# A change to a kernel

A Trainium2 kernel in raw Bass. Each change is traced through the code before it is run; then its result is given, and at the end why.

## The inputs

The reference program's inputs, by name, type and shape:

~~~text
x: float32 [1, 512, 512]
ctx_1024: float32 [1, 8192, 512]
itok_BxS_0_4095: int32 [1, 512]
itok_BxS2_1_4095: int32 [1, 8192]
L0_xattn_W_q: float32 [512, 512]
L0_xattn_b_q: float32 [512]
L0_xattn_W_kv: float32 [512, 1024]
L0_xattn_b_kv: float32 [1024]
L0_xattn_W_o: float32 [512, 512]
L0_xattn_b_o: float32 [512]
L0_attn_w_qkv: float32 [512, 1536]
L0_attn_w_o: float32 [512, 512]
L0_attn_log_scale: float32 [16]
L0_ffn_router_w: float32 [32, 512]
L0_ffn_router_bias: float32 [32]
L0_ffn_gate_w: float32 [32, 128, 512]
L0_ffn_up_w: float32 [32, 128, 512]
L0_ffn_down_w: float32 [32, 512, 128]
L0_ffn_sgate_w: float32 [512, 512]
L0_ffn_sup_w: float32 [512, 512]
L0_ffn_sdown_w: float32 [512, 512]
~~~

## The kernel

This version passes the check below. Parts that the changes do not touch are left out, as marked.

~~~python
import math
from contextlib import ExitStack
import concourse.bass as bass
from concourse import mybir
F32 = mybir.dt.float32
F32R = mybir.dt.float32r
BF16 = mybir.dt.bfloat16
I32 = mybir.dt.int32
ALU = mybir.AluOpType
ACT = mybir.ActivationFunctionType
AX = mybir.AxisListType.X
T = 512
D = 512
NCH = 16
NE = 36
# ... lines 16 to 56 left out
            FIRST_KEYS = s_ + 12
SECOND_KEYS = 12 * 8 * NCH + 2
# ... lines 59 to 78 stand in the diff
SLOTS_1 = 2048
PAIRS = 32
NXS = 6
NO = 4
SLOT = list(range(11)) + [0, 1, 2, 3, 4, 5, 6] + [7, 8, 9, 10, 0, 1, 2, 3, 4, 7, 8, 9, 10, 0, 1, 2]
def slot_use(n):
# ... lines 85 to 91 stand in the diff
    return range(2 if i < PAIRS - 1 else 1)
def build(nc, A, out):
    with ExitStack() as top:
        program(nc, A, out, top)
def program(nc, A, out, top):
    def sem(name):
        return top.enter_context(nc.semaphore(name))
# ... lines 99 to 103 left out
    def load(queue, to, of):
        to, of = (a.bitcast(F32) if a.dtype == F32R else a for a in (to, of))
        return queue.dma_start(to, of)
    pe, act, dve, pool, sp = nc.tensor, nc.scalar, nc.vector, nc.gpsimd, nc.sync
# ... lines 108 to 113 left out
    tscr = nc.dram_tensor("tscr", (2 * SLOTS_1, 1), I32, kind="Internal").ap()
    PS = top.enter_context(nc.psum_tensor("PS", [128, 8, 512], F32))
    base, sbp = stack()
    ident = sbp("ident", [128, 128])
    cst = sbp("cst", [128, 48])
    ones = sbp("ones", [128, 32])
    X = sbp("X", [128, 4, 512])
# ... lines 121 to 130 left out
    R = [sbr(f"R{i}", [128, 4, 512], F32R) for i in range(4)]
# ... lines 132 to 135 left out
    W0 = [W0_[:, i, :, :] for i in range(2)]
    o3 = sbc("o3", [128, 512])
# ... lines 138 to 165 left out
    vt = [qe[:, i, :].rearrange("p (j n) -> p j n", j=4) for i in range(3)]
# ... lines 167 to 175 left out
    v_in = [sem(f"v_in{i}") for i in range(3)]
# ... lines 177 to 297 left out
        for qt in range(4):
# ... lines 299 to 565 left out
        for i, part in enumerate((0, 1, 0)):
# ... lines 567 to 578 left out
        for row, part in ((0, 0), (32, 0), (64, 1)):
# ... lines 580 to 651 left out
    P = [sb2(f"P{i}", [128, 4, 512]) for i in range(4)]
# ... lines 653 to 659 left out
    O, DEN = PS[:, 6, :], PS[:, 7, :]
    wo_f = acc[1][0]
    rest_in, qw_in = sem("rest_in"), sem("qw_in")
    qk_made, pv_made, o_made, den_made = sem("qk_made"), sem("pv_made"), sem("o_made"), sem("den_made")
    exp_done, o_taken, oT_high, wo_high, sincos = (sem("exp_done"), sem("o_taken"), sem("oT_high"), sem("wo_high"),
# ... lines 665 to 670 left out
    def scores_done(s):
        return 2 * s + 2
    def second_pe():
# ... lines 674 to 676 left out
        for p in range(STEPS):
# ... lines 678 to 685 left out
            if p > 2:
                pe.wait_ge(exp_done, p - 2)
            for i in range(2):
                hd = 2 * pr + i
                ins = pe.matmul(PS[:, 2 * b + i, :], kp[n % 3][0:97, hd, j * 128:(j + 1) * 128], Qs(4 * hd + g),
                                start=True, stop=True)
# ... lines 692 to 723 stand in the diff
            for hd in range(4):
                ins = pe.matmul(PS[32 * hd:32 * hd + 32, 7, :], ones[:, :], acc[g % 2][i][:, hd, :],
                                start=False, stop=i == 1)
        ins.then_inc(den_made, 1)
    def second_act():
# ... lines 729 to 732 left out
        for p in range(STEPS):
# ... lines 734 to 738 left out
            act.activation(P[s % 4][:, 2 * pr:2 * pr + 2, :], PS[:, 2 * b:2 * b + 2, :], ACT.Exp,
                           scale=SCALE).then_inc(exp_done, 1)
# ... lines 741 to 744 left out
                act.activation(cs2[:, 0, :, :], cs2[:, 1, :, :], ACT.Abs).then_inc(sincos, 1)
# ... lines 746 to 757 stand in the diff
        act.wait_ge(o_made, g + 1)
        if g > 1:
            act.wait_ge(oT_low, g - 1)
        act.copy(on[g % 2][:, :], O).then_inc(o_taken, 1)
# ... lines 762 to 764 left out
    def second_dve():
# ... lines 766 to 768 left out
        dve.wait_ge(v_out, 16 * NCH)
# ... lines 770 to 776 stand in the diff
                    low_output(z // 64 - 1)
    def add_up(s):
        g, kt = s // 64, s % 64
        if on_pe(kt):
            return
        nth = kt - kt // 8
# ... lines 783 to 845 left out
    def second_sp():
# ... lines 847 to 851 left out
        load(sp, n2[:, :], A["c_pos"].to_broadcast([128, 512])).then_inc(rest_in, 16)
        load(sp, wo_f[:, :, :], A["wo_x"].rearrange("(k p) n -> p k n", p=128)).then_inc(rest_in, 16)
        load(sp, bo[:, :], A["b_o"].to_broadcast([128, 512])).then_inc(rest_in, 16)
        for p in range(STEPS):
            if p == 2 * 200 + 1:
# ... lines 857 to 863 stand in the diff
                        sp.wait_ge(qk_made, 8 * (n + 1))
                        load_k(n + 3)
                        sp.wait_ge(pv_made, 4 * (n + 1))
# ... lines 867 to 878 left out
    last_, sbe = stack()
    first_pair = sbe("first_pair", [128, 3072])
    rounded, sbr = stack()
    ws = [[sbr(f"w{p_}{x_}", [128, 4, 512], F32R) for p_ in "qk"] for x_ in "hl"]
    rounded.close()
# ... lines 884 to 896 stand in the diff
    qk = [sbq(f"qk{i}", [128, 4, 512]) for i in range(2)]
# ... lines 898 to 904 stand in the diff
    rt = [sbq(f"rt{i}", [128, 512]) for i in range(2)]
    P2 = [xT] + [sbq(f"P2{i}", [128, 4, 512]) for i in (1, 2)]
    PT = [sbq(f"PT{j}", [128, 4, 512 - 128 * j]) for j in range(4)]
    at_ = sbq("at", [128, 4, 512])
    wh, wl = ws[0] + [R[2]], ws[1] + [R[3]]
    vw_in, router_in = sem("vw_in"), sem("router_in")
    blank = sem("blank")
    outs, xT1_made, side_made, scored, pv2_made = (sem("outs"), sem("xT1_made"), sem("side_made"), sem("scored"),
                                                   sem("pv2_made"))
    xT2_made = sem("xT2_made")
    early_high, roots, xT1_high = (sem("early_high"), sem("roots"),
# ... lines 916 to 923 stand in the diff
    w_lows, split3 = sem("w_lows"), sem("split3")
    pair_in = [sem(f"pair_in{i}") for i in range(11)]
    slot_of = [first_pair[:, :], Wp[:, 0, :], Wp[:, 1, :], Wp[:, 2, :],
# ... lines 927 to 935 stand in the diff
        return [(qt, off, j) for qt, off in TILES[u % 3] for j in range(qt + 1)][2 * half:2 * half + 2]
# ... lines 937 to 974 left out
    def out_products(qt, o, parts, first, last):
        for k in parts:
            for i, (a_, b_) in enumerate(((0, 2), (0, 3), (1, 2))):
# ... lines 978 to 986 stand in the diff
                ins = pe.transpose(PS[:, 4 + t, c * 128:(c + 1) * 128], xn2[:, t, c * 128:(c + 1) * 128], ident[:, :])
            ins.then_inc(made, 1)
# ... lines 989 to 1000 stand in the diff
                project(part, g)
        for u in range(12):
# ... lines 1003 to 1011 left out
                weigh_group(u // 3 - 1)
# ... lines 1013 to 1036 stand in the diff
        for n in range(12):
            k, i = n // 3, n % 3
            if part < 2:
# ... lines 1040 to 1045 left out
    def scores(u, hp):
        g = u // 3
        if u % 3 == 0 and hp == 0:
            pe.wait_ge(rotated, 8 * g + 8)
        if u == 0 and hp == 0:
# ... lines 1051 to 1063 stand in the diff
            pe.wait_ge(raised, 2 * u + 2)
        for n, (qt, off, j) in enumerate(blocks(u, half)):
# ... lines 1066 to 1086 left out
        for qt in range(4):
            ins = pe.transpose(PS[:, side_bank(k), qt * 128:(qt + 1) * 128], recx[:, qt * 128:(qt + 1) * 128], ident[:, :])
        ins.then_inc(side_made, 1)
    def split_high(made, high):
        for t in range(4):
            act.wait_ge(made, t + 1)
            act.copy(R[0][:, :, t * 128:(t + 1) * 128],
# ... lines 1094 to 1108 stand in the diff
        split_high(xT1_made, xT1_high)
# ... lines 1110 to 1116 stand in the diff
        for u in range(12):
            raise_scores(u, 0)
# ... lines 1119 to 1149 left out
        for hd in (2 * hp, 2 * hp + 1):
# ... lines 1151 to 1159 left out
        qt, off, j = blocks(u, 0)[1]
# ... lines 1161 to 1172 left out
        for qt in range(4):
# ... lines 1174 to 1182 left out
        for qt in range(4):
            dve.tensor_scalar(xn2[:, qt, :], X[:, qt, :], mv[:, qt, 0:1], rstd[:, qt:qt + 1],
                              ALU.subtract, ALU.mult).then_inc(norms, 1)
    def split_low(high, low):
        for t in range(4):
            cols = slice(t * 128, (t + 1) * 128)
            dve.wait_ge(high, t + 1)
            dve.tensor_tensor(R[1][:, :, cols], PS[:, 4 + t, :].rearrange("p (c n) -> p c n", c=4),
                              R[0][:, :, cols].bitcast(F32), ALU.subtract).then_inc(low, 1)
    def third_dve():
        dve.wait_ge(den_made, 4)
        dve.reciprocal(rec3[:, :], DEN).then_inc(o3_done, 1)
# ... lines 1195 to 1205 stand in the diff
        for g in range(4):
            for part in range(2):
                rotate(part, g)
# ... lines 1209 to 1244 left out
        for qt, off in TILES[u % 3]:
# ... lines 1246 to 1250 left out
        for n, (qt, off, j) in enumerate(blocks(u, half)):
# ... lines 1252 to 1258 left out
    def weighted(g):
# ... lines 1260 to 1265 left out
        dve.tensor_copy(recx[:, :].rearrange("p (h o) -> p h o", o=32),
                        den[:, c].rearrange("p (h o) -> p h o", o=1).to_broadcast([128, 16, 32])).then_inc(shares, 1)
# ... lines 1268 to 1284 stand in the diff
        pool.wait_ge(side_made, SIDE["project", 2, 3] + 1)
        pool.wait_ge(qw_in, 48)
        for k in range(4):
            pool.tensor_copy(R[2][:, k, :], W0[0][:, k, :]).then_inc(wo2_high, 1)
            pool.wait_ge(wo2_high, k + 1)
            pool.tensor_tensor(R[3][:, k, :], W0[0][:, k, :], R[2][:, k, :].bitcast(F32), ALU.subtract).then_inc(w_lows, 1)
        for g in range(3):
            pool.wait_ge(at_done, g + 1)
            pool.tensor_copy(R[0][:, g, :], at_[:, g, :]).then_inc(split3, 1)
            pool.wait_ge(split3, 2 * g + 1)
            pool.tensor_tensor(R[1][:, g, :], at_[:, g, :], R[0][:, g, :].bitcast(F32), ALU.subtract).then_inc(split3, 1)
    def third_sp():
        sp.wait_ge(den_made, 4)
        load(sp, at_[:, :, :], wqkv[:, :, 1024:1536]).then_inc(vw_in, 16)
# ... lines 1299 to 1307 stand in the diff
        sp.wait_ge(side_made, SIDE["project", 1, 3] + 1)
        for n in range(1, 4):
# ... lines 1310 to 1317 stand in the diff
    third_pool()
    third_sp()
    third.close()
    fourth, sbm = stack()
    lg = sbm("lg", [128, 4, 32])
    m8 = sbm("m8", [128, 4, 8])
    sel8 = sbm("sel8", [128, 4, 8])
    M = sbm("M", [128, 4, 32])
    Mb = sbm("Mb", [128, 4, 32], BF16)
# ... lines 1327 to 1383 stand in the diff
        pe.wait_ge(h_made, e + 1)
# ... lines 1385 to 1396 stand in the diff
                          start=t == 0, stop=t == to)
# ... lines 1398 to 1407 left out
    def pair_products(i):
        n = load_of(i)
# ... lines 1410 to 1416 stand in the diff
                                gate_up(n, b, k), start=k == 0, stop=k == 3)
# ... lines 1418 to 1432 stand in the diff
        ins.then_inc(out_made, 1)
    def fourth_pe():
        pe.wait_ge(router_in, 80)
        for t in range(4):
            pe.wait_ge((xT2_act, xT2_dve)[t % 2], t // 2 + 1)
            for k in range(4):
# ... lines 1439 to 1456 stand in the diff
            if i < PAIRS:
                pair_products(i)
            if 0 < i <= PAIRS:
# ... lines 1460 to 1465 stand in the diff
        act.wait_ge(choice, 15)
# ... lines 1467 to 1473 stand in the diff
            act.activation(sgs[:, :], PS[:, SHARED[e][0], :], ACT.Silu).then_inc(silu_done, 1)
# ... lines 1475 to 1483 stand in the diff
                r = 64 * len(halves(z))
                act.wait_ge(out_made, z + 1)
# ... lines 1486 to 1491 stand in the diff
        dve.memset(sel8[:, :, 4:8], 3.0e38).then_inc(choice, 1)
        dve.memset(tiles[0][:, 0:32], 0.0)
        dve.memset(tiles[1][:, 0:32], 0.0).then_inc(choice, 1)
        dve.wait_ge(routed, 1)
        dve.wait_ge(router_in, 80)
# ... lines 1497 to 1509 left out
    def give_slots():
# ... lines 1511 to 1529 left out
        dve.tensor_tensor(over[:, :, :], over[:, :, :], of_tokens(gap[:, :]), ALU.mult).then_inc(choice, 1)
        dve.wait_ge(choice, 27)
        dve.tensor_tensor(place[:, :, :], place[:, :, :], over[:, :, :], ALU.subtract).then_inc(choice, 1)
        dve.wait_ge(choice, 28)
        for t in range(4):
# ... lines 1535 to 1547 stand in the diff
        dve.tensor_reduce(owner[:, :], c3, AX, ALU.add).then_inc(shares4, 1)
        dve.wait_ge(shares4, 2)
        dve.tensor_scalar(w_expert[:, :], owner[:, :], 31.0, None, ALU.min).then_inc(shares4, 1)
    def weigh_choices():
# ... lines 1552 to 1568 left out
        dve.wait_ge(shares4, 9)
        dve.tensor_scalar(wsum[:, :], wsum[:, :], 1e-12, None, ALU.max).then_inc(shares4, 1)
        dve.wait_ge(shares4, 10)
        dve.reciprocal(wsum[:, :], wsum[:, :]).then_inc(shares4, 1)
        dve.wait_ge(shares4, 11)
# ... lines 1574 to 1602 stand in the diff
            if i + 1 < PAIRS:
# ... lines 1604 to 1610 stand in the diff
                                  ALU.mult).then_inc(h_made, 1)
            if i:
                z = i - 1
                r = 64 * len(halves(z))
                dve.wait_ge(h_turned, z + 1)
# ... lines 1616 to 1630 stand in the diff
        pool.indirect_dma_start(xs[i % NXS][:, :], None, xscr, bass.IndirectOffsetOnAxis(ap=whose_x[:, i:i + 1], axis=0),
                                bounds_check=511, oob_is_err=False).then_inc(xs_in[i % NXS], 16)
    def store_outputs(i):
        r = 64 * len(halves(i))
        pool.wait_ge(o_done, i + 1)
        pool.indirect_dma_start(oscr, bass.IndirectOffsetOnAxis(ap=whose[0:r, i:i + 1], axis=0), O[i % NO][0:r, :], None,
                                bounds_check=2047, oob_is_err=False).then_inc(o_out[i % NO], 16)
    def fourth_pool():
        pool.wait_ge(xT2_act, 2)
        pool.wait_ge(xT2_dve, 2)
# ... lines 1641 to 1656 stand in the diff
            if i + NXS < PAIRS:
# ... lines 1658 to 1660 left out
    def load_further(n, b):
        k = 2 * (n - 18) + b
        e = sp.value_load(w_expert[0:1, k:k + 1], min_val=0, max_val=31)
        load(sp, weights(n, b), A["w_e"][bass.ds(e, 1)].rearrange("e p n -> (e p) n")).then_inc(pair_in[SLOT[n]], 16)
# ... lines 1665 to 1680 stand in the diff
                load_pair(n)
# ... lines 1682 to 1687 stand in the diff
        for t in range(4):
# ... lines 1689 to 1695 stand in the diff
    fourth_act()
# ... lines 1697 to 1703 left out
def kernel(**inputs):
# ... lines 1705 to 1708 left out
    I = {k: np.asarray(v) for k, v in inputs.items()}
    f = np.float32
    ar = {}
# ... lines 1712 to 1722 left out
    cols = np.concatenate([perm, 512 + perm, 1024 + np.arange(512)])
# ... lines 1724 to 1731 left out
    cst = np.zeros((128, 48), f)
# ... lines 1733 to 1743 left out
    ar["c_ident"] = np.eye(128, dtype=f)
    sel = np.zeros((9, 256), f)
    sel[p // 16, p] = 1.0
# ... lines 1747 to 1754 stand in the diff
    ar["c_mask"] = np.concatenate([below, below.T], axis=1)
    ar["router_w"] = np.ascontiguousarray(I["L0_ffn_router_w"].T)
    ar["router_b"] = I["L0_ffn_router_bias"].reshape(1, 32)
# ... lines 1758 to 1761 left out
    w_e = np.empty((NE, 128, 1536), f)
# ... lines 1763 to 1767 left out
    feed, A = {}, {}
    for name, a in ar.items():
        a = np.ascontiguousarray(a)
        feed["in_" + name] = a
        A[name] = nc.dram_tensor("in_" + name, a.shape, _mybir.dt.from_np(a.dtype), kind="ExternalInput").ap()
# ... lines 1773 to 1776 left out
~~~

## The check

Each version is built for the chip and then run in the instruction-level simulator with its race detector on. The run must end, and the outputs must be finite and agree with the reference within bounds. A version can fail by a data race, a semaphore race, a deadlock, NaN or inf, wrong values, a read of memory that it has not written, or a refusal by the build. The simulator fills memory that was never written with NaN and refuses most reads of bytes that still belong to an earlier tile.

## Change 1, to the kernel above

~~~diff
--- before.py
+++ after.py
@@ -59,20 +59,29 @@
 UNIT_SLOTS = 12 * len(UNITS)
 SLOTS = max(*SCORES_2, *MAXIMA, SECOND_KEYS) + 1
 STEPS = 2 * 4 * 4 * NCH
-VALUES, VALUES_END = {}, []
-turn_, queue_ = 0, []
+VALUES, queue_, due_ = {}, [], 0
+def on_pe(kt):
+    return kt % 8 == 7
+def pieces_of(z):
+    kt = z % 64
+    pieces = [(z, q, True) for q in ((None,) if kt in (0, 63) else range(2))]
+    if on_pe(kt):
+        pieces += [(z, q, False) for q in ((None,) if kt == 7 else range(2))]
+    return pieces
+def last_piece(piece):
+    return piece == pieces_of(piece[0])[-1]
+def value_tiles(pieces):
+    return [z for z, q, own in pieces if own and q != 0]
 for p_ in range(STEPS):
     VALUES[p_] = []
     if p_ % 2:
-        queue_.append(p_ // 2)
+        queue_ += pieces_of(p_ // 2)
     if p_ % 3 == 2:
-        turn_ += 1
-        for _ in range(1 + (turn_ % 2 == 0)):
-            if len(queue_) > 2:
-                VALUES[p_].append(queue_.pop(0))
+        due_ = min(due_ + 27, 34)
+        while due_ >= 8 and len(queue_) > 3 + p_ % 2 and 2 * queue_[0][0] + 4 <= p_:
+            VALUES[p_].append(queue_.pop(0))
+            due_ -= 8 * (2 if VALUES[p_][-1][1] is None else 1)
 VALUES_END = queue_
-def on_pe(kt):
-    return kt % 8 == 7
 def sums_done(z):
     g, kt = z // 64, z % 64
     return 56 * g + kt - kt // 8 + (not on_pe(kt))
@@ -85,7 +94,7 @@
     before = [k for k in range(n) if SLOT[k] == SLOT[n]]
     return len(before), before[-1] if before else None
 def landed(n):
-    return sum(16 if k < 18 or k == 33 else 32 for k in range(n + 1) if SLOT[k] == SLOT[n] )
+    return sum(16 if k < 18 else 32 for k in range(n + 1) if SLOT[k] == SLOT[n])
 def freed_by(n):
     return slot_use(n)[1]
 def halves(i):
@@ -692,32 +701,36 @@
             ins.then_inc(qk_made, 1)
             if p in (5, 7, 9):
                 maxima_rows(p // 2 - 1)
-            for z in VALUES[p]:
-                weigh_values(z)
+            for piece in VALUES[p]:
+                weigh_values(*piece)
+            for z in value_tiles(VALUES[p]):
                 if z >= 64 and z % 64 == 1:
                     denominators(z // 64 - 1)
-        for z in VALUES_END:
-            weigh_values(z)
+        for piece in VALUES_END:
+            weigh_values(*piece)
         denominators(3)
-    def weigh_values(z):
+    def weigh_values(z, q, own):
         n, j, g, kt = z // 4, z % 4, z // 64, z % 64
-        if j == 0:
-            pe.wait_ge(v_in[n % 3], 16 * (n // 3 + 1))
-        pe.wait_ge(exp_done, scores_done(z))
-        if kt == 0 and g:
-            pe.wait_ge(o_taken, g)
-        for hd in range(4):
-            ins = pe.matmul(PS[32 * hd:32 * hd + 32, 6, :], vt[n % 3][:, j, 32 * hd:32 * hd + 32], P[z % 4][:, hd, :],
-                            start=kt == 0, stop=kt == 63)
-        if kt == 63:
-            ins.then_inc(o_made, 1)
-        if on_pe(kt):
+        cols = slice(0, 512) if q is None else slice(256 * q, 256 * q + 256)
+        if own:
+            if j == 0:
+                pe.wait_ge(v_in[n % 3], 16 * (n // 3 + 1))
+            pe.wait_ge(exp_done, scores_done(z))
+            if kt == 0 and g:
+                pe.wait_ge(o_taken, g)
+            for hd in range(4):
+                ins = pe.matmul(PS[32 * hd:32 * hd + 32, 6, cols], vt[n % 3][:, j, 32 * hd:32 * hd + 32],
+                                P[z % 4][:, hd, cols], start=kt == 0, stop=kt == 63)
+            if kt == 63:
+                ins.then_inc(o_made, 1)
+        else:
             if kt == 7 and g:
                 pe.wait_ge(o_scaled, 2 * g - 1)
             for hd in range(4):
-                ins = pe.matmul(PS[32 * hd:32 * hd + 32, 7, :], ones[:, :], P[z % 4][:, hd, :],
+                ins = pe.matmul(PS[32 * hd:32 * hd + 32, 7, cols], ones[:, :], P[z % 4][:, hd, cols],
                                 start=kt == 7, stop=False)
-        ins.then_inc(pv_made, 1)
+        if last_piece((z, q, own)):
+            ins.then_inc(pv_made, 1)
     def denominators(g):
         pe.wait_ge(summed, 56 * (g + 1))
         for i in range(2):
@@ -746,12 +759,12 @@
             if p == 17:
                 act.wait_ge(rest_in, 48)
                 act.copy(R[2][:, :, :], wo_f[:, :, :]).then_inc(wo_high, 1)
-            for z in VALUES[p]:
+            for z in value_tiles(VALUES[p]):
                 if z % 64 == 63:
                     take_output(z // 64)
                 if z >= 64 and z % 64 == 6:
                     split_output(z // 64 - 1)
-        for z in VALUES_END:
+        for z in value_tiles(VALUES_END):
             if z % 64 == 63:
                 take_output(z // 64)
     def take_output(g):
@@ -770,7 +783,7 @@
         for p in range(STEPS):
             if p % 2:
                 add_up(p // 2)
-            for z in VALUES[p]:
+            for z in value_tiles(VALUES[p]):
                 if z >= 64 and z % 64 == 2:
                     scale_output(z // 64 - 1)
                 if z >= 64 and z % 64 == 6:
@@ -857,7 +870,7 @@
                 sp.wait_ge(den_made, 3)
                 for i in range(2):
                     load(sp, W0[i][:, :, :], wqkv[:, :, i * 512:(i + 1) * 512]).then_inc(qw_in, 16)
-            for z in VALUES[p]:
+            for z in value_tiles(VALUES[p]):
                 if z % 4 == 3:
                     n = z // 4
                     if n + 3 < NB:
@@ -884,13 +897,12 @@
     Wp = sbe("Wp", [128, 3, 3072])
     rw = sbe("rw", [128, 4, 32])
     rb = sbe("rb", [128, 32])
-    rows = sbe("rows", [128, 102])
+    rows = sbe("rows", [128, 230])
     tri = sbe("tri", [128, 128])
     V2 = sbe("V2", [128, 4, 512])
-    nobody = sbe("nobody", [128, PAIRS], I32)
     tri_b = sbe("tri_b", [128, 128], BF16)
     ones_b = sbe("ones_b", [128, 128], BF16)
-    token = sbe("token", [128, 16], I32)
+    token = sbe("token", [128, 16])
     xT = sbe("xT", [128, 4, 512])
     third, sbq = stack()
     xn2 = V2
@@ -898,7 +910,7 @@
     swp = [sbq(f"swp{i}", [128, 512]) for i in range(2)]
     idr = sbq("idr", [128, 128], F32R)
     mask = sbq("mask", [128, 256])
-    mkr = sbq("mkr", [128, 128], F32R)
+    mkr = sbq("mkr", [128, 384], F32R)
     nmx = sbq("nmx", [128, 64])
     den = sbq("den", [128, 64])
     recx = sbq("recx", [128, 512])
@@ -916,8 +928,7 @@
                                                   sem("xT1_high"))
     vw_high, side_act, raised, at_high = sem("vw_high"), sem("side_act"), sem("raised"), sem("at_high")
     wo2_high, xT2_act = sem("wo2_high"), sem("xT2_act")
-    o3_done, qw_low, norms, xT1_low, rotated = (sem("o3_done"), sem("qw_low"), sem("norms"), sem("xT1_low"),
-                                                sem("rotated"))
+    o3_done, norms, xT1_low, rotated = sem("o3_done"), sem("norms"), sem("xT1_low"), sem("rotated")
     shifts, side_dve, shares, at_done, at_low = (sem("shifts"), sem("side_dve"), sem("shares"), sem("at_done"),
                                                  sem("at_low"))
     xT2_dve = sem("xT2_dve")
@@ -927,9 +938,9 @@
                cs2[:, :, :, :].rearrange("p a b c -> p (a b c)")[:, 0:3072]]
     def load_pair(n):
         e = 32 + 2 * n if n < 2 else 2 * (n - 2)
-        i = SLOT[n]
-        load(sp, slot_of[i].rearrange("p (e n) -> p e n", e=2),
-             A["w_e"][e:e + 2].rearrange("e p n -> p e n")).then_inc(pair_in[i], 16)
+        i, many = SLOT[n], 1 if n == 1 else 2
+        load(sp, slot_of[i].rearrange("p (e n) -> p e n", e=2)[:, 0:many, :],
+             A["w_e"][e:e + many].rearrange("e p n -> p e n")).then_inc(pair_in[i], 16)
     ROWS = [slice(32 * hd, 32 * hd + 32) for hd in range(4)]
     TILES = (((3, 0),), ((2, 0),), ((1, 0), (0, 256)))
     def blocks(u, half):
@@ -978,9 +989,10 @@
                 ins = pe.matmul(o, R[a_][:, k, qt * 128:(qt + 1) * 128], R[b_][:, k, :],
                                 start=first and k == parts[0] and i == 0, stop=last and k == parts[-1] and i == 2)
         return ins
-    def turn_input(nth, made, spare):
-        for _ in range(18):
+    def keep_busy(n, spare):
+        for _ in range(n):
             pe.matmul(PS[:, spare, :], R[3][:, 0, 0:128], R[3][:, 0, :], start=True, stop=True)
+    def turn_input(nth, made):
         for t in range(4):
             pe.wait_ge(norms, 17 * nth + 14 + t)
             for c in range(4):
@@ -989,12 +1001,15 @@
     def third_pe():
         pe.wait_ge(oT_low, 3)
         pe.wait_ge(wo_low, 1)
-        for qt in range(4):
+        for qt in range(3):
             out_products(qt, PS[:, qt, :], (0, 1, 2), True, False)
         pe.wait_ge(o3_done, 3)
-        for qt in range(4):
+        for qt in range(3):
             out_products(qt, PS[:, qt, :], (3,), False, True).then_inc(outs, 1)
-        turn_input(0, xT1_made, 4)
+        out_products(3, PS[:, 3, :], (0, 1, 2, 3), True, True).then_inc(outs, 1)
+        keep_busy(13, 4)
+        turn_input(0, xT1_made)
+        keep_busy(6, 2)
         pe.wait_ge(xT1_low, 4)
         for g in range(4):
             for part in range(2):
@@ -1013,24 +1028,26 @@
             if u:
                 turn_over(u - 1, 0)
         turn_over(10, 1)
+        pe.wait_ge(split3, 6)
+        pe.wait_ge(w_lows, 16)
+        pe.wait_ge(raised, 23)
+        out_products(0, PS[:, 2, :], (0, 1, 2), True, False)
         turn_over(11, 0)
         turn_over(11, 1)
+        out_products(1, PS[:, 3, :], (0, 1, 2), True, False)
         weigh_group(3)
-        pe.wait_ge(split3, 6)
-        pe.wait_ge(w_lows, 12)
         pe.wait_ge(raised, 24)
-        for qt in range(4):
-            out_products(qt, PS[:, 2 + qt, :], (0, 1, 2), True, False)
+        out_products(2, PS[:, 4, :], (0, 1, 2), True, False)
         pe.wait_ge(at_low, 1)
-        for qt in range(4):
+        for qt in range(3):
             out_products(qt, PS[:, 2 + qt, :], (3,), False, True).then_inc(outs, 1)
-        turn_input(1, xT2_made, 0)
+        out_products(3, PS[:, 5, :], (0, 1, 2, 3), True, True).then_inc(outs, 1)
+        keep_busy(13, 0)
+        turn_input(1, xT2_made)
     def project(part, u):
         k_ = SIDE["project", part, u]
-        if part == 0 and u == 0:
-            pe.wait_ge(qw_low, 1)
-        if part and (part, u) in ((1, 0), (2, 0)):
-            pe.wait_ge(w_lows, 4 * part)
+        if u == 0:
+            pe.wait_ge(w_lows, 4 * part + 4)
         if k_ > 2:
             side_emptied(pe, k_ - 3)
         cols = slice(u * 128, (u + 1) * 128)
@@ -1051,13 +1068,22 @@
             pe.wait_ge(vw_high, 3)
         if u:
             pe.wait_ge(raised, 2 * (u - 1) + hp + 1)
-        for qt, off in TILES[u % 3]:
+        if u % 3 == 2:
+            for hd in (2 * hp, 2 * hp + 1):
+                pe.matmul(PS[:, 2 + hd, 0:384], idr[:, :], mkr[:, :], start=True, stop=False)
+            for qt, off in TILES[2]:
+                w = 128 * (qt + 1)
+                for hd in (2 * hp, 2 * hp + 1):
+                    ins = pe.matmul(PS[:, 2 + hd, off:off + w], qk[0][ROWS[hd], g, qt * 128:(qt + 1) * 128],
+                                    qk[1][ROWS[hd], g, 0:w], start=False, stop=qt == 0)
+        else:
+            (qt, off), = TILES[u % 3]
             w = 128 * (qt + 1)
             for hd in (2 * hp, 2 * hp + 1):
                 pe.matmul(PS[:, 2 + hd, off:off + w], qk[0][ROWS[hd], g, qt * 128:(qt + 1) * 128],
                           qk[1][ROWS[hd], g, 0:w], start=True, stop=False)
             for hd in (2 * hp, 2 * hp + 1):
-                ins = pe.matmul(PS[:, 2 + hd, off + w - 128:off + w], idr[:, :], mkr[:, :], start=False, stop=True)
+                ins = pe.matmul(PS[:, 2 + hd, off + w - 128:off + w], idr[:, :], mkr[:, 128:256], start=False, stop=True)
         ins.then_inc(scored, 1)
     def turn_over(u, half):
         if half == 0:
@@ -1094,15 +1120,15 @@
                      PS[:, 4 + t, :].rearrange("p (c n) -> p c n", c=4)).then_inc(high, 1)
     def third_act():
         act.wait_ge(den_made, 4)
+        act.wait_ge(qw_in, 32)
+        act.copy(wh[0][:, :, :], W0[0][:, :, :]).then_inc(early_high, 1)
+        act.copy(wh[1][:, :, :], W0[1][:, :, :]).then_inc(early_high, 1)
+        act.wait_ge(o3_done, 2)
+        act.activation(R[0][:, 3, :], o3[:, :], ACT.Identity, bias=cst[:, 19:20]).then_inc(early_high, 1)
         act.wait_ge(steps2, 33)
         act.wait_ge(sincos, 1)
         act.activation(cs2[:, 1, :, :], cs2[:, 1, :, :], ACT.Sin, scale=cst[:, 20:21]).then_inc(sincos, 1)
         act.activation(cs2[:, 0, :, :], cs2[:, 0, :, :], ACT.Sin, scale=-1.0, bias=hpi[:, 0:1]).then_inc(sincos, 1)
-        act.wait_ge(o3_done, 2)
-        act.activation(R[0][:, 3, :], o3[:, :], ACT.Identity, bias=cst[:, 19:20]).then_inc(early_high, 1)
-        act.wait_ge(qw_in, 32)
-        act.copy(wh[0][:, :, :], W0[0][:, :, :]).then_inc(early_high, 1)
-        act.copy(wh[1][:, :, :], W0[1][:, :, :]).then_inc(early_high, 1)
         act.activation(dmy[:, 0:1], epst[:, 0:1], ACT.Sqrt)
         act.wait_ge(norms, 12)
         act.activation(rstd[:, :], mv[:, :, 1], ACT.Sqrt, bias=epst[:, 0:1]).then_inc(roots, 1)
@@ -1110,7 +1136,9 @@
         act.wait_ge(vw_in, 32)
         act.copy(wh[2][:, :, :], at_[:, :, :]).then_inc(vw_high, 1)
         act.copy(idr[:, :], ident[:, :]).then_inc(vw_high, 1)
-        act.copy(mkr[:, :], mask[:, 0:128]).then_inc(vw_high, 1)
+        act.mul(mkr[:, 0:128], mask[:, 0:128], 0.0)
+        act.copy(mkr[:, 128:256], mask[:, 0:128])
+        act.copy(mkr[:, 256:384], mask[:, 0:128]).then_inc(vw_high, 1)
         for g in range(4):
             for part in range(2):
                 take_projection(part, g)
@@ -1195,11 +1223,9 @@
         dve.wait_ge(o3_done, 1)
         dve.wait_ge(o_taken, 4)
         dve.tensor_tensor(o3[:, :], o3[:, :], rec3[:, :], ALU.mult).then_inc(o3_done, 1)
-        dve.wait_ge(early_high, 1)
+        dve.wait_ge(early_high, 3)
         dve.scalar_tensor_tensor(R[1][:, 3, :], o3[:, :], cst[:, 19:20], R[0][:, 3, :].bitcast(F32),
                                  ALU.add, ALU.subtract).then_inc(o3_done, 1)
-        dve.wait_ge(early_high, 2)
-        dve.tensor_tensor(wl[0][:, :, :], W0[0][:, :, :], wh[0][:, :, :].bitcast(F32), ALU.subtract).then_inc(qw_low, 1)
         dve.wait_ge(x_bias, 4)
         norm_input(0, 0)
         split_low(xT1_high, xT1_low)
@@ -1268,17 +1294,17 @@
         side_emptied(dve, SIDE["share", g])
         dve.wait_ge(pv2_made, g + 1)
         if g == 0:
-            dve.wait_ge(w_lows, 8)
+            dve.wait_ge(w_lows, 12)
         dve.tensor_tensor(at_[:, g, :], PS[:, 7, :], rt[g % 2][:, :], ALU.mult).then_inc(at_done, 1)
     def third_pool():
         pool.wait_ge(den_made, 4)
-        pool.memset(nobody[:, :], 1 << 20).then_inc(blank, 1)
         pool.memset(ones_b[:, :], 1.0).then_inc(blank, 1)
+        for i in range(2):
+            pool.wait_ge(early_high, i + 1)
+            for k in range(4):
+                pool.tensor_tensor(wl[i][:, k, :], W0[i][:, k, :], wh[i][:, k, :].bitcast(F32), ALU.subtract).then_inc(w_lows, 1)
         pool.wait_ge(router_in, 80)
         pool.tensor_copy(tri_b[:, :], tri[:, :]).then_inc(blank, 1)
-        pool.wait_ge(early_high, 3)
-        for k in range(4):
-            pool.tensor_tensor(wl[1][:, k, :], W0[1][:, k, :], wh[1][:, k, :].bitcast(F32), ALU.subtract).then_inc(w_lows, 1)
         pool.wait_ge(vw_high, 1)
         for k in range(4):
             pool.tensor_tensor(wl[2][:, k, :], at_[:, k, :], wh[2][:, k, :].bitcast(F32), ALU.subtract).then_inc(w_lows, 1)
@@ -1299,9 +1325,9 @@
         load(sp, mask[:, :], A["c_mask"]).then_inc(vw_in, 16)
         load(sp, rw[:, :, :], A["router_w"].rearrange("(k p) n -> p k n", p=128)).then_inc(router_in, 16)
         load(sp, rb[:, :], A["router_b"].to_broadcast([128, 32])).then_inc(router_in, 16)
-        sp.wait_ge(qw_low, 1)
+        sp.wait_ge(w_lows, 4)
         load(sp, W0[0][:, :, :], A["w_o"].rearrange("(k p) n -> p k n", p=128)).then_inc(qw_in, 16)
-        load(sp, rows[:, :], A["c_rows"].to_broadcast([128, 102])).then_inc(router_in, 16)
+        load(sp, rows[:, :], A["c_rows"].to_broadcast([128, 230])).then_inc(router_in, 16)
         load(sp, tri[:, :], A["c_tri"]).then_inc(router_in, 16)
         load(sp, token[:, :], A["c_token"]).then_inc(router_in, 16)
         load_pair(0)
@@ -1310,8 +1336,6 @@
             load_pair(n)
         sp.wait_ge(rotated, 32)
         load_pair(4)
-        sp.wait_ge(blank, 1)
-        load(sp, tscr.rearrange("(p i) o -> p (i o)", i=PAIRS), nobody[:, :]).then_inc(vw_in, 16)
     third_pe()
     third_act()
     third_dve()
@@ -1327,57 +1351,71 @@
     shift4 = sbm("shift4", [128, 4])
     exps = sbm("exps", [128, 4, 32])
     total = sbm("total", [128, 4])
-    over = sbm("over", [128, 4, 32])
+    over = M
     place = sbm("place", [128, 4, 32])
-    gap = sbm("gap", [128, 32])
-    steps = sbm("steps", [128, 32, 7])
+    gap = nobody = sbm("gap", [128, 32])
     tiles = [sbm(f"tiles{i}", [128, 64]) for i in range(2)]
     a8 = sbm("a8", [128, 4, 8])
     at_slot = sbm("at_slot", [128, 4, 4], I32)
-    row = sbm("row", [128, 4, 4], I32)
+    low = sbm("low", [128, 4, 4], I32)
+    lowf = sbm("lowf", [128, 16])
+    highf = sbm("highf", [128, 16])
     whose = sbm("whose", [128, PAIRS], I32)
     whose_x = sbm("whose_x", [128, PAIRS], I32)
     owner = sbm("owner", [128, 31])
     w_expert = sbm("w_expert", [128, 31], I32)
-    cmp_ = sbm("cmp", [128, 992])
+    cmp_ = sbm("cmp", [128, 1024])
+    steps = cmp_[:, 0:224].rearrange("p (e s) -> p e s", e=32)
+    diag = cmp_[:, :].rearrange("p (n m) -> p n m", n=8)
     wj = sbm("wj", [128, 4, 4])
     wsum = sbm("wsum", [128, 4])
     hs = [sbm(f"hs{i}", [128, 512]) for i in range(2)]
+    in_pair = hs[1][:, :].rearrange("p (c n) -> p c n", c=16)
     sgs = sbm("sgs", [128, 512])
     xs = [sbm(f"xs{i}", [128, 512]) for i in range(NXS)]
     xsT = [sbm(f"xsT{i}", [128, 4, 128]) for i in range(2)]
     sg = [sbm(f"sg{i}", [128, 128]) for i in range(2)]
     h = [sbm(f"h{i}", [128, 128]) for i in range(2)]
     hT = [sbm(f"hT{i}", [128, 128]) for i in range(2)]
-    O = [sbm(f"O{i}", [128, 512]) for i in range(NO)]
+    O_ = sbm("O_", [128, NO, 512])
+    O = [O_[:, i, :] for i in range(NO)]
+    in_row = O_[:, :, :].rearrange("p i n -> p (i n)").rearrange("p (c n) -> p c n", c=16)
     Wq = sbm("Wq", [128, 3, 3072])
     slot_of += [plain[:, 3072 * i:3072 * (i + 1)] for i in range(2)]
     slot_of += [W0_[:, :, :, :].rearrange("p a b c -> p (a b c)")[:, 0:3072]]
     slot_of += [Wq[:, i, :] for i in range(3)]
     G = plain[:, :].rearrange("p (t j d) -> p t j d", t=4, j=4)
     first_rows, gap_rows, tile_rows, step_rows = rows[:, 0:32], rows[:, 32:64], rows[:, 64:95], rows[:, 95:102]
+    numbers = rows[:, 102:230]
+    table = PS[:, 7, 256:256 + PAIRS]
     def weights(n, b):
         return slot_of[SLOT[n]][:, 1536 * b:1536 * (b + 1)]
     def gate_up(n, b, k):
         return weights(n, b)[:, 0:1024].rearrange("p (u k n) -> p u k n", u=2, k=4)[:, :, k, :]
     def load_of(i):
         return 2 + i
-    x_kept, table_made, table_in, x_out = sem("x_kept"), sem("table_made"), sem("table_in"), sem("x_out")
+    x_kept, x_out = sem("x_kept"), sem("x_out")
     xs_in = [sem(f"xs_in{i}") for i in range(NXS)]
     o_out = [sem(f"o_out{i}") for i in range(NO)]
     g_in = [sem(f"g_in{t}") for t in range(4)]
     routed, ranks, shared_out = sem("routed"), sem("ranks"), sem("shared_out")
+    table_made, weighed = sem("table_made"), sem("weighed")
     xs_turned, gu_made, h_turned, out_made = sem("xs_turned"), sem("gu_made"), sem("h_turned"), sem("out_made")
-    exps_done, silu_done, o_done = sem("exps_done"), sem("silu_done"), sem("o_done")
-    choice, shares4 = sem("choice"), sem("shares4")
+    exps_done, silu_done, o_done, diag_done = sem("exps_done"), sem("silu_done"), sem("o_done"), sem("diag_done")
+    choice, shares4, listed = sem("choice"), sem("shares4"), sem("listed")
     xsT_done, h_made, hT_done, x_done = sem("xsT_done"), sem("h_made"), sem("hT_done"), sem("x_done")
-    SHARED = ((4, 5), (2, 3), (4, 5), (4, 5))
+    SHARED = ((4, 5), (2, 3), (4, 5), (4, 6))
+    SHARED_IN = ((0, 0), (0, 1), (1, 0), (33, 1))
+    LAST = (0, 1, 5, 7)
     def shared_products(e):
+        pe.wait_ge(pair_in[SLOT[SHARED_IN[e][0]]], landed(SHARED_IN[e][0]))
         for i in range(2):
             for k in range(4):
                 if e == 0 and i == 0 and k == 2:
                     rank_choices()
-                ins = pe.matmul(PS[:, SHARED[e][i], :], weights(e // 2, e % 2)[:, i * 512 + k * 128:i * 512 + (k + 1) * 128],
+                if e == 1 and i == 1 and k == 1:
+                    fill_table()
+                ins = pe.matmul(PS[:, SHARED[e][i], :], weights(*SHARED_IN[e])[:, i * 512 + k * 128:i * 512 + (k + 1) * 128],
                                 xT[:, k, :], start=k == 0, stop=k == 3)
             ins.then_inc(gu_made, 1)
     def shared_down(e):
@@ -1385,12 +1423,33 @@
         for t in range(4):
             if e == 0 and t == 2:
                 pe.wait_ge(h_made, 2)
-            ins = pe.matmul(PS[:, t, :], hs[e % 2][:, t * 128:(t + 1) * 128], weights(e // 2, e % 2)[:, 1024:1536],
-                            start=e == 0, stop=e == 3)
+            ins = pe.matmul(PS[:, t, :], hs[e % 2][:, t * 128:(t + 1) * 128], weights(*SHARED_IN[e])[:, 1024:1536],
+                            start=e == 0, stop=e == 2)
         ins.then_inc(shared_out, 1)
+    def fill_table():
+        pe.wait_ge(listed, 9)
+        for n in range(16):
+            ins = pe.matmul(table, in_row[:, n, :], in_pair[:, n, :], start=n == 0, stop=n == 15)
+        ins.then_inc(table_made, 1)
+    def last_part():
+        pe.wait_ge(h_made, 3 + PAIRS - 1)
+        pe.wait_ge(xsT_done, PAIRS - 1)
+        shared_products(3)
+        pe.wait_ge(h_made, 3 + PAIRS + 1)
+        pe.wait_ge(hT_done, PAIRS)
+        pe.wait_ge(xsT_done, PAIRS)
+        for t in range(4):
+            pe.matmul(PS[:, LAST[t], :], hs[1][:, t * 128:(t + 1) * 128], weights(33, 1)[:, 1024:1536],
+                      start=True, stop=False)
+        pe.wait_ge(diag_done, 8)
+        for t in range(4):
+            pe.wait_ge(g_in[t], 16)
+            for j in (2, 3):
+                ins = pe.matmul(PS[:, LAST[t], :], diag[:, 2 * t + j - 2, :], G[:, t, j, :], start=False, stop=j == 3)
+            ins.then_inc(weighed, 1)
     def rank_choices():
         pe.wait_ge(choice, 14)
-        pe.wait_ge(blank, 3)
+        pe.wait_ge(blank, 2)
         for to in range(4):
             for t in range(to + 1):
                 pe.matmul(PS[:, 6, 32 * to:32 * to + 32], (tri_b if t == to else ones_b)[:, :], Mb[:, t, :],
@@ -1410,7 +1469,7 @@
         pe.wait_ge(xsT_done, i + 1)
         pe.wait_ge(pair_in[SLOT[n]], landed(n))
         if i > 1:
-            pe.wait_ge(h_made, 4 + i - 1)
+            pe.wait_ge(h_made, 3 + i - 1)
         for k in range(4):
             for b in halves(i):
                 ins = pe.matmul(PS[64 * b:64 * b + 64, 4 + i % 2, 0:256], xsT[i % 2][:, k, 64 * b:64 * b + 64],
@@ -1418,15 +1477,19 @@
         ins.then_inc(gu_made, 1)
     def turn_hidden(i):
         r = 64 * len(halves(i))
-        pe.wait_ge(h_made, 4 + i + 1)
+        pe.wait_ge(h_made, 3 + i + 1)
         if i > 1:
             pe.wait_ge(hT_done, i - 1)
+        else:
+            pe.wait_ge(x_done, i + 1)
         pe.transpose(PS[:, i % 2, 0:r], h[i % 2][0:r, :], ident[0:r, 0:r]).then_inc(h_turned, 1)
     def pair_down(i):
         n = load_of(i)
         pe.wait_ge(hT_done, i + 1)
         if i > 1:
             pe.wait_ge(o_done, i - 1)
+        else:
+            pe.wait_ge(x_done, i + 3)
         for b in halves(i):
             ins = pe.matmul(PS[64 * b:64 * b + 64, 2 + i % 2, :], hT[i % 2][:, 64 * b:64 * b + 64],
                             weights(n, b)[:, 1024:1536], start=True, stop=True)
@@ -1439,18 +1502,14 @@
                 ins = pe.matmul(PS[:, 1, 32 * t:32 * t + 32], xT[:, k, t * 128:(t + 1) * 128], rw[:, k, :],
                                 start=k == 0, stop=k == 3)
         ins.then_inc(routed, 1)
-        pe.wait_ge(pair_in[SLOT[0]], landed(0))
         shared_products(0)
-        pe.wait_ge(pair_in[SLOT[1]], landed(1))
         shared_products(1)
         shared_down(0)
-        for e in (2, 3):
-            pe.wait_ge(h_made, e)
-            shared_products(e)
-            shared_down(e - 1)
+        pe.wait_ge(h_made, 2)
+        shared_products(2)
+        shared_down(1)
         turn_tokens(0)
-        shared_down(3)
-        pe.wait_ge(x_done, 4)
+        shared_down(2)
         for i in range(PAIRS + 2):
             if i + 1 < PAIRS:
                 turn_tokens(i + 1)
@@ -1460,6 +1519,7 @@
                 turn_hidden(i - 1)
             if i > 1:
                 pair_down(i - 2)
+        last_part()
     def fourth_act():
         act.wait_ge(norms, 34)
         load(act, xscr.rearrange("(t p) d -> p t d", p=128), xn2[:, :, :]).then_inc(x_kept, 16)
@@ -1467,7 +1527,7 @@
         for t in range(4):
             act.activation(exps[:, t, :], lg[:, t, :], ACT.Exp, bias=shift4[:, t:t + 1],
                            accum_out=total[:, t:t + 1]).then_inc(exps_done, 1)
-        for e in range(4):
+        for e in range(3):
             act.wait_ge(gu_made, 2 * e + 1)
             if e:
                 act.wait_ge(h_made, e)
@@ -1475,9 +1535,9 @@
         for i in range(PAIRS + 2):
             if i < PAIRS:
                 r = 64 * len(halves(i))
-                act.wait_ge(gu_made, 8 + i + 1)
+                act.wait_ge(gu_made, 6 + i + 1)
                 if i > 1:
-                    act.wait_ge(h_made, 4 + i - 1)
+                    act.wait_ge(h_made, 3 + i - 1)
                 act.activation(sg[i % 2][0:r, :], PS[0:r, 4 + i % 2, 0:128], ACT.Silu).then_inc(silu_done, 1)
             if i > 1:
                 z = i - 2
@@ -1486,6 +1546,13 @@
                 if z >= NO:
                     act.wait_ge(o_out[z % NO], 16 * (z // NO))
                 act.copy(O[z % NO][0:r, :], PS[0:r, 2 + z % 2, :]).then_inc(o_done, 1)
+            if i == 8:
+                act.wait_ge(shares4, 12)
+                for n in range(8):
+                    act.mul(diag[:, n, :], ident[:, :], wj[:, n // 2, n % 2 + 2:n % 2 + 3]).then_inc(diag_done, 1)
+        act.wait_ge(gu_made, 6 + PAIRS + 1)
+        act.wait_ge(h_made, 3)
+        act.activation(sgs[:, :], PS[:, SHARED[3][0], :], ACT.Silu).then_inc(silu_done, 1)
     def of_tokens(a):
         return a.rearrange("p (o e) -> p o e", o=1).to_broadcast([128, 4, 32])
     def choose():
@@ -1535,13 +1602,34 @@
             dve.max(a8[:, t, :], place[:, t, :]).then_inc(choice, 1)
         dve.wait_ge(choice, 32)
         dve.tensor_scalar(at_slot[:, :, :], a8[:, :, 0:4], -1.0, 8192.0, ALU.mult, ALU.add).then_inc(choice, 1)
+    def list_slots():
+        def spread(a, n):
+            return a.rearrange("p (c o) -> p c o", o=1).to_broadcast([128, 16, n])
+        def of_choices(a, n):
+            return a.rearrange("p (o n) -> p o n", o=1).to_broadcast([128, 16, n])
         dve.wait_ge(choice, 33)
-        dve.tensor_scalar(row[:, :, :], at_slot[:, :, :], 127, 5, ALU.bitwise_and, ALU.logical_shift_left).then_inc(choice, 1)
-        dve.tensor_scalar(at_slot[:, :, :], at_slot[:, :, :], 7, None, ALU.logical_shift_right).then_inc(choice, 1)
-        dve.wait_ge(choice, 35)
-        dve.tensor_tensor(row[:, :, :], row[:, :, :], at_slot[:, :, :], ALU.bitwise_or).then_inc(choice, 1)
+        dve.tensor_scalar(low[:, :, :], at_slot[:, :, :], 127, None, ALU.bitwise_and).then_inc(listed, 1)
+        dve.tensor_scalar(at_slot[:, :, :], at_slot[:, :, :], 7, None, ALU.logical_shift_right).then_inc(listed, 1)
+        dve.wait_ge(listed, 1)
+        dve.tensor_copy(lowf[:, :], low[:, :, :].rearrange("p t j -> p (t j)")).then_inc(listed, 1)
+        dve.wait_ge(listed, 2)
+        dve.tensor_copy(highf[:, :], at_slot[:, :, :].rearrange("p t j -> p (t j)")).then_inc(listed, 1)
+        dve.wait_ge(listed, 4)
+        dve.tensor_tensor(in_pair[:, :, :], of_choices(numbers[:, 0:32], 32), spread(highf[:, :], 32),
+                          ALU.is_equal).then_inc(listed, 1)
+        dve.wait_ge(listed, 5)
+        dve.tensor_tensor(in_pair[:, :, :], in_pair[:, :, :], spread(token[:, :], 32), ALU.mult).then_inc(listed, 2)
+        dve.tensor_tensor(in_row[:, :, :], of_choices(numbers, 128), spread(lowf[:, :], 128),
+                          ALU.is_equal).then_inc(listed, 2)
+    def list_choices():
+        dve.wait_ge(table_made, 1)
+        dve.tensor_scalar(nobody[:, :], table, 0.0, float(1 << 20), ALU.is_equal, ALU.mult).then_inc(listed, 1)
+        dve.wait_ge(listed, 10)
+        dve.scalar_tensor_tensor(whose[:, :], table, -1.0, nobody[:, :], ALU.add, ALU.add).then_inc(listed, 1)
+        dve.wait_ge(listed, 11)
+        dve.tensor_scalar(whose_x[:, :], whose[:, :], 2, None, ALU.logical_shift_right).then_inc(listed, 1)
     def find_owners():
-        c3 = cmp_[:, :].rearrange("p (k e) -> p k e", e=32)
+        c3 = cmp_[:, 0:992].rearrange("p (k e) -> p k e", e=32)
         dve.tensor_tensor(c3, tiles[1][:, 32:64].rearrange("p (o e) -> p o e", o=1).to_broadcast([128, 31, 32]),
                           tile_rows.rearrange("p (k o) -> p k o", o=1).to_broadcast([128, 31, 32]), ALU.is_le).then_inc(shares4, 1)
         dve.wait_ge(shares4, 1)
@@ -1574,29 +1662,29 @@
         dve.tensor_tensor(wj[:, :, :], wj[:, :, :], wsum[:, :].rearrange("p (t o) -> p t o", o=1).to_broadcast([128, 4, 4]),
                           ALU.mult).then_inc(shares4, 1)
     def shared_hidden(e):
-        dve.wait_ge(silu_done, e + 1)
-        dve.wait_ge(gu_made, 2 * e + 2)
+        before = 0 if e < 3 else PAIRS
+        dve.wait_ge(silu_done, before + e + 1)
+        dve.wait_ge(gu_made, before + 2 * e + 2)
         if e > 1:
             dve.wait_ge(shared_out, e - 1)
         dve.tensor_tensor(hs[e % 2][:, :], sgs[:, :], PS[:, SHARED[e][1], :], ALU.mult).then_inc(h_made, 1)
     def empty_tokens(i):
         dve.wait_ge(xs_turned, i + 1)
         if i > 1:
-            dve.wait_ge(gu_made, 8 + i - 1)
+            dve.wait_ge(gu_made, 6 + i - 1)
         dve.tensor_copy(xsT[i % 2][:, :, :], PS[:, 6 + i % 2, :].rearrange("p (k n) -> p k n", k=4)).then_inc(xsT_done, 1)
     def fourth_dve():
         choose()
         give_slots()
+        list_slots()
         shared_hidden(0)
+        list_choices()
         find_owners()
         shared_hidden(1)
         weigh_choices()
         shared_hidden(2)
-        dve.wait_ge(table_in, 16)
-        dve.tensor_scalar(whose_x[:, :], whose[:, :], 2, None, ALU.logical_shift_right).then_inc(shares4, 1)
-        shared_hidden(3)
         empty_tokens(0)
-        dve.wait_ge(shared_out, 4)
+        dve.wait_ge(shared_out, 3)
         for t in range(4):
             dve.tensor_tensor(X[:, t, :], X[:, t, :], PS[:, t, :], ALU.add).then_inc(x_done, 1)
         for i in range(PAIRS + 1):
@@ -1604,7 +1692,7 @@
                 empty_tokens(i + 1)
             if i < PAIRS:
                 r = 64 * len(halves(i))
-                dve.wait_ge(silu_done, 4 + i + 1)
+                dve.wait_ge(silu_done, 3 + i + 1)
                 if i > 1:
                     dve.wait_ge(h_turned, i - 1)
                 dve.tensor_tensor(h[i % 2][0:r, :], sg[i % 2][0:r, :], PS[0:r, 4 + i % 2, 128:256],
@@ -1616,15 +1704,19 @@
                 if z > 1:
                     dve.wait_ge(out_made, z - 1)
                 dve.tensor_copy(hT[z % 2][:, 0:r], PS[:, z % 2, 0:r]).then_inc(hT_done, 1)
-        dve.wait_ge(shares4, 13)
+        shared_hidden(3)
+        dve.wait_ge(shares4, 12)
         dve.wait_ge(x_done, 4)
         for t in range(4):
             dve.wait_ge(g_in[t], 16)
-            for j in range(4):
+            for j in range(2):
                 if j:
-                    dve.wait_ge(x_done, 4 + 4 * t + j)
+                    dve.wait_ge(x_done, 4 + 3 * t + j)
                 dve.scalar_tensor_tensor(X[:, t, :], G[:, t, j, :], wj[:, t, j:j + 1], X[:, t, :],
                                          ALU.mult, ALU.add).then_inc(x_done, 1)
+            dve.wait_ge(weighed, t + 1)
+            dve.wait_ge(x_done, 4 + 3 * t + 2)
+            dve.tensor_tensor(X[:, t, :], X[:, t, :], PS[:, LAST[t], :], ALU.add).then_inc(x_done, 1)
     def fetch_tokens(i):
         if i >= NXS:
             pool.wait_ge(xs_turned, i - NXS + 1)
@@ -1641,16 +1733,9 @@
         for i in range(NXS):
             ins = pool.memset(xs[i][:, :], 0.0)
         ins.then_inc(blank, 1)
-        pool.wait_ge(choice, 36)
-        pool.wait_ge(vw_in, 48)
-        for t in range(4):
-            for j in range(4):
-                pool.indirect_dma_start(tscr, bass.IndirectOffsetOnAxis(ap=row[:, t, j:j + 1], axis=0),
-                                        token[:, 4 * t + j:4 * t + j + 1], None,
-                                        bounds_check=2 * SLOTS_1 - 1, oob_is_err=False).then_inc(table_made, 16)
-        pool.wait_ge(shares4, 13)
+        pool.wait_ge(listed, 12)
         pool.wait_ge(x_kept, 16)
-        pool.wait_ge(blank, 4)
+        pool.wait_ge(blank, 3)
         for i in range(NXS):
             fetch_tokens(i)
         for i in range(PAIRS + 2):
@@ -1665,16 +1750,14 @@
     def fourth_sp():
         sp.wait_ge(outs, 8)
         sp.wait_ge(at_low, 1)
-        sp.wait_ge(w_lows, 12)
+        sp.wait_ge(w_lows, 16)
         for n in range(5, 11):
             load_pair(n)
-        sp.wait_ge(table_made, 256)
-        load(sp, whose[:, :], tscr.rearrange("(p i) o -> p (i o)", i=PAIRS)).then_inc(table_in, 16)
         sp.wait_ge(shares4, 3)
         for n in range(11, 34):
             before = freed_by(n)
             if before < 2:
-                sp.wait_ge(shared_out, 2 * before + 2)
+                sp.wait_ge(shared_out, before + 2)
             else:
                 sp.wait_ge(out_made, before - 1)
             if n < 18:
@@ -1682,6 +1765,7 @@
             else:
                 for b in halves(n - 2):
                     load_further(n, b)
+        load(sp, weights(33, 1), A["w_e"][35]).then_inc(pair_in[SLOT[33]], 16)
         for i in range(NO):
             sp.wait_ge(o_out[i], 16 * len(range(i, PAIRS, NO)))
         sp.wait_ge(out_made, PAIRS)
@@ -1689,7 +1773,7 @@
             load(sp, G[:, t, :, :].rearrange("p j d -> p (j d)"),
                  oscr.rearrange("(t p j) d -> t p (j d)", p=128, j=4)[t]).then_inc(g_in[t], 16)
         for t in range(4):
-            sp.wait_ge(x_done, 4 + 4 * t + 4)
+            sp.wait_ge(x_done, 4 + 3 * t + 3)
             load(sp, out[0, t * 128:(t + 1) * 128, :], X[:, t, :]).then_inc(x_out, 16)
         sp.wait_ge(x_out, 64)
     fourth_pe()
@@ -1747,8 +1831,9 @@
     sel[8, 128:] = 1.0
     ar["c_sel"] = sel
     e = np.arange(32, dtype=f)
-    ar["c_rows"] = np.concatenate([8192 - 64 * e, SLOTS_1 - 64 - 64 * e, e[0:31], 64 * e[1:8]]).reshape(1, 102).astype(f)
-    ar["c_token"] = (4 * (p[:, None] + 128 * (np.arange(16)[None, :] // 4)) + np.arange(16)[None, :] % 4).astype(np.int32)
+    ar["c_rows"] = np.concatenate([8192 - 64 * e, SLOTS_1 - 64 - 64 * e, e[0:31], 64 * e[1:8],
+                                   np.arange(128)]).reshape(1, 230).astype(f)
+    ar["c_token"] = (1 + 4 * (p[:, None] + 128 * (np.arange(16)[None, :] // 4)) + np.arange(16)[None, :] % 4).astype(f)
     ar["c_tri"] = (p[:, None] < p[None, :]).astype(f)
     ar["c_pos"] = np.arange(512, dtype=f).reshape(1, 512)
     below = np.where(p[None, :] <= p[:, None], 0.0, NEG).astype(f)
~~~

### Trace

1. Hunks in order.
- `VALUES` holds half-width pieces; `weigh_values` splits banks 6 and 7 by `cols`; ACT, DVE and SP use `value_tiles`.
- `landed(33)` counts 32; `load_pair(1)` loads one expert.
- `rows` 230 wide, `mkr` 384 wide, `token` fp32; `qw_low` removed.
- `third_pe`: `keep_busy`, reordered `out_products` on banks 0 to 5; `w_lows` counts rise by 4.
- `scores`: mask matmul first when `u % 3 == 2`.
- `third_act`, `third_dve`, `third_pool`: `early_high` order changes, `wl[0]` moves to Pool, `blank` loses one.
- Fourth phase: aliases `over = M`, `gap = nobody`, `steps`/`diag` in `cmp_`, `in_pair` in `hs[1]`, `in_row` in `O_`, `table` in bank 7.
- `fill_table`, `list_slots`, `list_choices` replace the `tscr` scatter; `last_part` uses banks 4, 6, then 0, 1, 5, 7.

2. Pieces. Piece (0, None) is queued at p=1. At p=5 the queue holds 5 > 4 and 4 <= 5, so it pops; `exp_done` 2 comes from p=0,1. `kt` 0 and 63 stay whole, as does the `kt == 7` piece on bank 7, so each `start=True` covers the whole bank and halves only accumulate. `pv_made` rises once per z, on the last piece, and the Trainium skill, "TensorE: Matmul & The Clock Gate", states that matmuls complete in program order. Capacity is up to 34 per 3 steps against about 27 needed, so the lag is bounded by the queue floor of about 4 pieces, roughly two tiles as before. ACT's wait for reuse of `P[s % 4]` is left out.

3. SP position. For z%4==3 with `on_pe`, `value_tiles` names z before its extra pieces. SP then waits on `pv_made >= 4(n+1)`, which PE reaches without a later SP load of group n. No cycle.

4. `early_high` and `w_lows`. ACT gives 1 = `wh[0]`, 2 = `wh[1]`, 3 = `R[0][:, 3]`; DVE waits for 3. Pool gives `wl[0]` 1 to 4, `wl[1]` 5 to 8, `wl[2]` 9 to 12, `R[3]` 13 to 16. `project` waits 4, 8, 12; `weighted` 12; PE and SP 16. Are Pool's `wl` writes after the second-phase users of those bytes? `pool.wait_ge(den_made, 4)` opens `third_pool`. Reload of `W0[0]` waits `w_lows >= 4`, which implies `early_high >= 1`. All counts agree.

5. `keep_busy(6, 2)` overwrites bank 2. It follows `turn_input(0)`, whose waits on `norms >= 14+t` follow `norm_input(0, 0)` on DVE. The bank read lies in left-out lines, but `xn2` depends on it through `X`, so it is complete. `keep_busy(13, 0)` stands where the old spare loop on bank 0 stood.

6. Early `out_products`. Bank 2 at `raised >= 23`: `scores` waits `raised >= 2(u-1)+hp+1` before rewriting banks of half hp, so 23 frees banks 2 and 3 for u=11, and 24 frees 4 and 5. Can `split3 >= 6` be met before `turn_over(11, 0)`? It needs `at_done` 3, from `weigh_group(2)`, issued inside the loop as `u // 3 - 1`. The DVE position of `weighted(2)` is left out.

7. Mask matmul. `start=True` over columns 0:384 writes zeros, mask, mask; qt=1 adds on 0:256, qt=0 on 256:384. The diagonal blocks 128:256 and 256:384 receive the mask. `mkr[:, 0:128]` is `mask * 0.0`, finite if `NEG` is finite; its value is left out. `vw_high` 3 sits on the last of three ACT writes in a FIFO queue.

8. `list_slots`. `listed`: 1, 2, 3, 4, 5, 7, 9, all on DVE; `fill_table` waits 9, then 10, 11, 12. The in-place shift of `at_slot` follows its read on the same engine, as a write after read. `table` holds token+1 up to 2048; an empty slot gives -1 + 2^20, beyond both bounds (2047; shifted 262143 > 511). Overflow slots with a high part of 32 or more match no column and drop out.

9. Order of `fill_table`. It sits inside `shared_products(1)`; `list_slots` needs only `choice` 33, which rests on `rank_choices` inside `shared_products(0)`. Its `start` is on bank 7 while the open group is on bank 3. `hs[1]` is overwritten in `shared_hidden(1)` after `list_choices` waited for `table_made`. `O_` is first written by ACT after `out_made`, a later matmul. `turn_tokens(1)` on bank 7 waits on `xs_in`, which follows `listed >= 12`. Does bank 7 have a late third-phase reader? `weighted(3)` precedes `list_slots` on DVE.

10. Aliases. `nobody` overwrites `gap` after `give_slots` finished (`choice` 33). `over = M` and the use of `cmp_` in `weigh_choices` are decided in left-out lines. `diag` is written after `shares4 >= 12`, the last step of `weigh_choices`.

11. Counts. `gu_made` 6 before pairs, 38 after, then 39, 40; `shared_hidden(3)` waits 32+6+2 = 40 and `silu_done` 36; `h_made` 3+32+1 = 36. `x_done`: 4, then 3 per t, 16 in all. `blank`: 1, 2, 3. `turn_hidden` and `pair_down` for i=0,1 wait `x_done` 1 to 4 for banks 0 to 3.

12. Slots. Slot 1 is used by n = 1, 12, 23, 32; slot 2 by 2, 13, 24, 33. `landed(33)` = 16+16+32+32 = 96, and `pair_products(31)` and `shared_products(3)` both wait for that full value. The extra load follows `out_made >= 23`. For n=11 `shared_out >= 2`, n=12 `>= 3`: the last reads of slots 0 and 1.

13. `last_part`, banks 4 and 6. Bank 4 was last read by h[30], count 3+31 = 34, matching the wait. Bank 6 was last read by `empty_tokens(30)`, count 31, matching. Banks 0, 1, 5, 7 wait `hT_done` 32, `h_made` 36, `xsT_done` 32.

14. `sgs` for the last Silu. ACT waits `h_made >= 3`, the last earlier reader. `hs[1]` was last read by `shared_down(1)`, covered by `shared_out >= 2`.

15. Final sum. `G` aliases `plain`, loaded after `out_made >= 32`. Expert 35 lies in slot 2, `Wp[:, 1]`, not in `plain`. DVE reads bank `LAST[t]` after `weighed >= t+1` while PE writes another bank. j=0,1 on DVE and j=2,3 through `diag[2t+j-2]` = `wj[t, j]` give all four terms. Rows of `G` are read in full by both versions.

16. Space. Added: `rows` 512 B, `mkr` 1024 B in the third phase, `cmp_` 128 B, `lowf`/`highf` 128 B. Removed in the fourth: `over` 512, `steps` 896, `nobody` 128. The total cannot be formed; the third phase grows by about 1.4 KiB.

17. Operands. `dve.scalar_tensor_tensor(whose, table, ...)` has one PSUM input. ACT writes F32R `mkr` by `mul`; the Trainium skill does not say whether that is refused. Pool touches no PSUM.

18. Weighing. No printed line shows a certain fault. Possible ones, in order met: space in the third phase, reuse of `P` against the new piece schedule, the aliases of step 10. The riskiest new access is the PE write of `table` in bank 7 with its reads of `in_row` and `in_pair`, closed by `pe.wait_ge(listed, 9)` and `dve.wait_ge(table_made, 1)`. The version is expected to pass.

Verdict before the run: it passes the check (chance of passing: 62 in 100).

### Result

The version failed with a data race.

~~~text
RaceCondition: Single-core race (core 0)
WRITE(R3) without proper synchronization with prior op READ(R3) which is PE instruction #7070, but this WRITE is only synchronized with PE instructions through #7064.
Prior Instruction I-15558 :  PE Matmult out=[dt.float32@PS_set+1024:[[4096, 128], [1, 512]]] in=[dt.float32r@R3_set:[[2048, 128], [1, 512]], dt.float32r@R3_set:[[2048, 128], [1, 128]]] start_tensor_calc=True stop_tensor_calc=True tile_size=(128, 128) tile_position=(0, 0) 
Current Instruction I-16762 :  PL TensorTensor wait:S[vw_high]>=1 out=[dt.float32r@R3_set:[[2048, 128], [1, 512]]] in=[dt.float32@at_set:[[2048, 128], [1, 512]], dt.float32@R2_set:[[2048, 128], [1, 512]]] op=AluOpType.subtract  update:S[w_lows]++1
~~~

## Trying a fix

The current instruction is Pool's subtraction from `at_` and `R2` into `R3`, `wl[2]` behind `pool.wait_ge(vw_high, 1)`. The prior reader, PE #7070, writes `PS_set+1024`, bank 2: it is the last matmul of the added `keep_busy(6, 2)`, which reads `R[3]`. ACT gives `vw_high` 1 after `split_high`, whose last wait, `xT1_made` 4, covers PE through the transposes, hence #7064. The six new matmuls, #7065 to #7070, follow that increment. The old spare loop preceded the transposes. Pool needs a PE signal from behind these six. The first projection signals `side_made` and follows them, so waiting for it suffices and keeps the filler work. The other two `keep_busy` calls still precede their transposes, and the later `R[3]` write already waits for `project` 2, 3.

~~~diff
--- before.py
+++ after.py
@@ -1307,4 +1307,5 @@
         pool.tensor_copy(tri_b[:, :], tri[:, :]).then_inc(blank, 1)
         pool.wait_ge(vw_high, 1)
+        pool.wait_ge(side_made, SIDE["project", 0, 0] + 1)
         for k in range(4):
             pool.tensor_tensor(wl[2][:, k, :], at_[:, k, :], wh[2][:, k, :].bitcast(F32), ALU.subtract).then_inc(w_lows, 1)
~~~

The first projection comes after `keep_busy(6, 2)` on PE, so its signal covers #7065 to #7070. It needs `w_lows` 4 and `xT1_low` 4, neither of which rests on `wl[2]`, so no cycle arises; no count or space changes. The remaining risk lies in what the race hid: `split3 >= 6` before `turn_over(11, 0)`, and the aliases `over = M` and `cmp_`, which rest on left-out lines. A pass is somewhat more likely than not. Chance of passing: 66 in 100.

The patched version passed the check.

The run confirms that the added wait clears the race and that nothing behind it fails the check; the patched version was not run on a chip. It cures the fault and undoes no line of the change. It orders more than the fillers need: Pool's `wl[2]` split no longer overlaps the first projection, where an increment on the last filler, with Pool waiting for it, would do. That `project` raises `side_made` is likely from the printed waits; its line is left out.

## Why change 1 failed

The rule is the checker's: a write must be synchronized with every earlier read of the same bytes by another engine, whether or not the value read is used. A wait covers PE only up to the matmul that raised the count, and fillers that increment nothing are covered only by a later increment.

Before the change all 18 fillers stood ahead of the transposes, so `xT1_made` covered them.

By the printed code only the checker objects: a read does not alter `R[3]`, no printed line reads the filler's product, and `scores` rewrites bank 2 with `start=True`. The patch therefore restores an order that the checker demands; by these lines it changes no value of the output. Neither version was run on a chip.

The trace in hindsight. Step 5 visited the faulty line and checked half of it: "`keep_busy(6, 2)` overwrites bank 2." It ordered the PSUM write and never asked about the operands `R[3][:, 0, 0:128]` and `R[3][:, 0, :]`.

Step 4 listed "`wl[2]` 9 to 12, `R[3]` 13 to 16" as if they were two buffers, and asked only about "second-phase users of those bytes". The printed `wh, wl = ws[0] + [R[2]], ws[1] + [R[3]]` shows that they are one. Following Pool's wait back through ACT to PE would have shown where the chain ends.

Two smaller corrections. In step 2 the refill is 27 per 3 steps and 34 is only the cap on `due_`. In step 16 the removed `nobody` was an `sbe` buffer, not a fourth-phase one.

Step 18 was false in saying "No printed line shows a certain fault": `keep_busy(6, 2)`, the alias of `wl[2]` and Pool's wait on `vw_high` are all printed. The patched version leaves the lines behind the three possible faults of step 18 unchanged, so the check finds no fault in them.

To carry over. When a filler matmul is added or moved in raw Bass, check its SBUF operands as well as its PSUM bank: resolve their aliases, find the next writer on another engine, and follow that writer's waits back to a PE increment at or after the filler.
